# A change to a kernel

A Trainium2 kernel in raw Bass. Each change is traced through the code before it is run; then its result is given, and at the end why.

## The inputs

The reference program's inputs, by name, type and shape:

~~~text
x: float32 [32, 64, 256]
ctx_1024: float32 [32, 1601, 256]
L0_xattn_Wq: float32 [256, 256]
L0_xattn_Wk: float32 [256, 256]
L0_xattn_Wv: float32 [256, 256]
L0_attn_Wq: float32 [256, 64]
L0_attn_Wk: float32 [256, 64]
L0_attn_Wv: float32 [256, 256]
L0_ffn_w1: float32 [1024, 256]
L0_ffn_conv_w: float32 [1024, 1, 3]
L0_ffn_conv_b: float32 [1024]
L0_ffn_w2: float32 [256, 1024]
L1_xattn_W_kv: float32 [256, 512]
L1_xattn_W_q: float32 [256, 256]
L1_xattn_W_proj: float32 [256, 256]
L1_xattn_b_proj: float32 [256]
L1_attn_Wq: float32 [16, 16, 16]
L1_attn_Wk: float32 [16, 16, 16]
L1_attn_Wv: float32 [16, 16, 16]
L1_attn_W_O: float32 [256, 256]
L1_ffn_router_w: float32 [8, 256]
L1_ffn_gate_w: float32 [8, 1024, 256]
L1_ffn_up_w: float32 [8, 1024, 256]
L1_ffn_down_w: float32 [8, 256, 1024]
~~~

## The kernel

This version passes the check below. Parts that the changes do not touch are left out, as marked.

~~~python
from contextlib import ExitStack
import concourse.bass as bass
from concourse import mybir
ALU = mybir.AluOpType
ACT = mybir.ActivationFunctionType
F32 = mybir.dt.float32
F32R = mybir.dt.float32r
I32 = mybir.dt.int32
BF16 = mybir.dt.bfloat16
AX = mybir.AxisListType.X
P = 128
B, S, D = 32, 64, 256
NK = 1601
NKP = NK + 1
TILES = B * S // P
KT = D // P
KEY_TILES = -(-NK // P)
LAST_KEYS = NK - (KEY_TILES - 1) * P
HEADS, HD = 16, 16
PAIRS = HEADS // 2
HPT = P // HD
HID = 1024
HT = HID // P
EXPERTS = 8
CHUNK = 512
CHUNKS = B * S // CHUNK
TPC = CHUNK // P
BPC = CHUNK // S
UJ = HT // 2
UW = 2 * KT * UJ * P + UJ * D
UP_GATE = 2 * KT * UJ * P
SLOT_TILE = 256
SUBS = SLOT_TILE // P
SLOT_TILES = (2 * B * S - EXPERTS) // SLOT_TILE + EXPERTS
UNITS = 2 * SLOT_TILES
ROW = D + 4
RAWS = 3
TOKEN_BUFS = 3
VW = HD + 1
EPS = 1e-5
MASKED = -1e30
MAGIC = 12582912.0
KEY_CHUNKS = [(c, min(512, NK - c)) for c in range(0, NK, 512)]
HALF = NKP // 2 + NKP // 2 % 2
MAX_CHUNKS = [(0, 512), (512, HALF - 512), (HALF, 512), (HALF + 512, NKP - HALF - 512)]
PROJ_CHUNKS = [(0, HALF - 400), (HALF - 400, 400), (HALF, 400), (HALF + 400, NKP - HALF - 400)]
CTX_PARTS = 2
MAX_UNITS = 2 * PAIRS
K_PIECES = [("k", o, c) for o in range(KT) for c in range(len(PROJ_CHUNKS))]
V_PIECES = [("v", t, min(t + 2, KEY_TILES)) for t in range(0, KEY_TILES, 2)]
PIECES = K_PIECES + V_PIECES
PIECE_AFTER = (0, 2, 3, 4, 5, 7, 9, 10, 12, 13, 15)
CTX_STEPS = (1, 2, 6, 7)
PROBS = 3
QUARTERS = 4
HPQ = HEADS // QUARTERS
WEIGHTS = dict(sq=64, sk=64, sv=D, cq=D, hq=P, hk=P, hv=P, router=EXPERTS)
A_WEIGHTS = ("sq", "sk", "sv")
def at_head(h):
    return (2 * (h // 4 % 2) + h // 8) * 4 * S + h % 4 * S
def keys_of(t):
    return P if t < KEY_TILES - 1 else LAST_KEYS
class Tally:
    def __init__(self, **per):
        self.base, self.done, self.trip, self.per = 0, 0, None, per
        self.rate = 0
    def up(self, n=1):
        self.done += n
        return self.now()
    def now(self, less=0):
        fixed = self.base + self.done - less
        return fixed if self.trip is None else self.trip * self.rate + fixed
    def enter(self, phase, trip, first=0):
        self.rate = self.per.get(phase, 0)
        self.base, self.done, self.trip = self.base + self.done - first * self.rate, 0, trip
    def leave(self, phase, trips, first=0):
        assert self.done == self.rate, (phase, self.done, self.rate)
        self.base, self.done, self.trip = self.base + (first + trips) * self.rate, 0, None
def build(nc, io, out):
    ctx = ExitStack()
    with ctx:
        def sb(name, shape, dt=F32):
            return ctx.enter_context(nc.sbuf_tensor(name, shape, dt))
        def sem(name):
            return ctx.enter_context(nc.semaphore(name))
# ... lines 86 to 101 left out
        small = sb("small", [P, 96])
        onesb = sb("onesb", [P, P], BF16)
        head_of = sb("head_of", [P, HPT])
        causal = sb("causal", [P, P])
        cat = sb("cat", [P, D])
# ... lines 107 to 113 left out
        def scope():
            held = ExitStack()
            return held, lambda name, shape, dt=F32: held.enter_context(nc.sbuf_tensor(name, shape, dt))
# ... lines 117 to 164 left out
        sideB = sb_b("sideB", [P, 3584])
# ... lines 166 to 191 left out
        PS = ctx.enter_context(nc.psum_tensor("PS", [P, 8 * 512], F32))
        slots_d = nc.dram_tensor("slots_d", (SLOT_TILES * SLOT_TILE, ROW), F32).ap()
        sum_d = nc.dram_tensor("sum_d", (B * S + SLOT_TILE, D), F32).ap()
        def bank(n, width=512, rows=slice(0, P), at=0):
            return PS[rows, 512 * n + at:512 * n + at + width]
        ctxTv = ctxT[:, :, :].rearrange("p b (k n) -> p b k n", k=KT)
# ... lines 198 to 215 left out
        diag = big[:, 640:1152].rearrange("p (k t) -> p k t", k=TPC)
        rowscale = big[:, 1152:1664]
        hpad = [work[:, 0, 600 * n:600 * n + BPC * (S + 2)].rearrange("p (b t) -> p b t", b=BPC) for n in range(3)]
        hacc = [work[:, 1, 512 * n:512 * n + 512] for n in range(2)]
        hmax = big[:, 1664:2176]
        qT = sideB[:, 0:256].rearrange("p (k t) -> p k t", k=KT)
        sqT = sideB[:, 256:512].rearrange("p (k t) -> p k t", k=KT)
        skT = sideB[:, 512:768].rearrange("p (k t) -> p k t", k=KT)
        s4 = [sideB[:, 768 + 512 * n:1280 + 512 * n].rearrange("p (h t) -> p h t", h=HPQ) for n in range(2)]
        skbd = [sideB[:, 1792 + 512 * n:2304 + 512 * n].rearrange("p (h t) -> p h t", h=HPQ) for n in range(2)]
        v4 = sideB[:, 2816:3072]
        p4T = sideB[:, 3072:3584].rearrange("p (h t) -> p h t", h=HPQ)
        k_raw = [sideB[:, 768 + 512 * n:1280 + 512 * n] for n in range(2)]
        wkv_raw = probs[:, 0, :]
        def vals_of(n, t):
            all_of = vals[:, n, 0:KEY_TILES * HEADS * VW].rearrange("p (t h d) -> p t h d", h=HEADS, d=VW)
            return all_of[:, t, :, :]
        s4_max = small[:, 40:44]
        s4_nmax = [small[:, 44 + 4 * n:48 + 4 * n] for n in range(2)]
        s4_sum = [small[:, 52 + 4 * n:56 + 4 * n] for n in range(2)]
        s4_inv = [small[:, 60 + 4 * n:64 + 4 * n] for n in range(2)]
        logits, rp, ro1, ro2, rc = (rt[:, P * n:P * n + P].rearrange("p (t e) -> p t e", e=EXPERTS) for n in range(5))
        def unit_parts(m):
            gate, up = (m[:, KT * UJ * P * n:KT * UJ * P * (n + 1)].rearrange("p (k h) -> p k h", k=KT) for n in range(2))
            return gate, up, m[:, 2 * KT * UJ * P:UW].rearrange("p (j n) -> p j n", j=UJ)
        S_ = {n: sem(n) for n in """
            first_in weights_in consts_ready ctxT_in ctxN_in ctxB_in wkv_in out_stored
            vec_step pool_step ln_var ln_rstd xn_ready xn_ps xnT_ready xs_ready xs_ps xsT_ready
            fold_ps fold_ready tern_sum tern_ps
            qk_ps qk_ready scores_ps nmax_ready probsA_ready pT_ps pT_ready av_ps att_ready attT_ps attT_ready outA_ps x_done
            qkv_ps qkv_ready ss_ps snmax_ready sp_ready spT_ps spT_ready so_ps
            xq_ready xqT_ps xqT_ready diag_ready rows_ps rows_ready h_ps h_scaled conv_mid conv_done silu_done odd_scaled
            hmax_ready hmaxT_ps hq_ready o_ps
            wkv_hi_ready wkv_lo_ready ctx_hi_ready ctx_lo_ready proj_ps k_raw_ready k_hi_ready k_lo_ready v_ready mx_ps mx_red m8_ready m8T_ps shift_ready
            qB_ps qB_ready q_hi_ready q_lo_ready qbd_hi_ready qbd_lo_ready sc_ps pr_ready pv_done sums_ready den_ps cp_zero cp_in ones_ready attn_ready
            po_ps sqkv_ps sqkv_ready skbd_ready s4_ps s4_masked p4_ready p4T_ps p4T_ready o4_ps cat_ready wo_ps
            logits_ps logits_sb gates_ready rexp_in rexp_out rsum_ready rsum_ps
            ids_ready mask_ready ranks_ps slots_ready experts_ready pads_in x_spread sum_in tile0_in tile1_in tile2_in raw0_in raw1_in raw2_in
            xgT_ps xg_hi_ready xg_lo_ready wide_hi wide_lo down_hi down_lo
            g_ps u_ps silu_g_ready hidden_ready h_hi_ready h_lo_ready down_ps eo_ready added
# ... lines 256 to 258 left out
        NCONST = 22
# ... lines 260 to 268 left out
        FIRST_IN = 16 * len(first_loads)
        WEIGHTS_IN = 16 * len(loads)
        XDONE_A = 2 * TILES
        XDONE_F = XDONE_A + TILES
        XDONE_B = XDONE_F + 3 * TILES
        XNT_READY_B = 3 * TILES
        @block.sync
        def _(sp):
            for dst, src in first_loads:
                sp.dma_start(dst, src).then_inc(s.first_in, 16)
            def pair_of(src, i):
                return src[bass.ds(2 * i, 2), :, :].rearrange("b p n -> p b n")
# ... lines 281 to 293 left out
            for h in range(HEADS):
                g, j = divmod(h, 4)
                sp.dma_start(w_cp4[32 * j:32 * j + HD, g, :], io["w_cp"][h % HPT * HD:h % HPT * HD + HD, h // HPT, :]).then_inc(s.cp_in, 16)
            for a in range(KT):
                if a:
# ... lines 299 to 304 left out
            for k in range(SUBS):
                sp.dma_start(slots_d.rearrange("(i s p) c -> s p i c", s=SUBS, p=P)[k],
                             pad_rows[:, k, None, :].broadcast_to([P, SLOT_TILES, ROW])).then_inc(s.pads_in, 16)
            with sp.Fori(1, B) as n:
                for a in range(KT):
# ... lines 310 to 314 left out
            def load_tile(i):
                if i >= TOKEN_BUFS:
                    sp.wait_ge(s.xgT_ps, i - TOKEN_BUFS + 1)
                    sp.wait_ge(s.added, 16 * SUBS * (i - TOKEN_BUFS + 1))
                sp.dma_start(xg[i % TOKEN_BUFS][:, :, :], slots_d[i * SLOT_TILE:(i + 1) * SLOT_TILE, :].rearrange("(s p) c -> p s c", p=P))\
                  .then_inc((s.tile0_in, s.tile1_in, s.tile2_in)[i % TOKEN_BUFS], 16)
            def load_unit(u, first):
                if u >= RAWS:
                    sp.wait_ge(s.wide_lo, u - RAWS + 1)
                    sp.wait_ge(s.down_lo, u - RAWS + 1)
                sp.dma_start(unit_raw[u % RAWS][:, :], io["experts"][bass.ds(first + u % 2, 1), :, :].rearrange("e p n -> (e p) n"))\
                  .then_inc((s.raw0_in, s.raw1_in, s.raw2_in)[u % RAWS], 16)
# ... lines 327 to 343 left out
        def _(g):
# ... lines 345 to 348 left out
            g.memset(onesb[:, :], 1.0).then_inc(s.consts_ready, 1)
            g.memset(head_of[:, :], 1.0).then_inc(s.consts_ready, 1)
            g.memset(causal[:, :], 0.0).then_inc(s.consts_ready, 1)
            g.memset(neghalf[:, :], -0.5).then_inc(s.consts_ready, 1)
            g.memset(eps[:, :], EPS).then_inc(s.consts_ready, 1)
# ... lines 354 to 358 left out
            g.affine_select(out=ident[:, :], in_=ident[:, :], compare_op=ALU.not_equal, fill=1.0, base=0,
                            pattern=[[-1, P]], channel_multiplier=1).then_inc(s.consts_ready, 1)
            g.affine_select(out=head_of[:, :], in_=head_of[:, :], compare_op=ALU.is_ge, fill=0.0, base=0,
                            pattern=[[-HD, HPT]], channel_multiplier=1).then_inc(s.consts_ready, 1)
            g.affine_select(out=causal[:, :], in_=causal[:, :], compare_op=ALU.is_ge, fill=MASKED, base=0,
                            pattern=[[-1, P]], channel_multiplier=1).then_inc(s.consts_ready, 1)
            g.wait_ge(s.consts_ready, 20)
            g.affine_select(out=head_of[:, :], in_=head_of[:, :], compare_op=ALU.is_ge, fill=0.0, base=HD - 1,
                            pattern=[[HD, HPT]], channel_multiplier=-1).then_inc(s.consts_ready, 1)
            g.wait_ge(s.consts_ready, 21)
            g.memset(causal[S:P, 0:S], MASKED).then_inc(s.consts_ready, 1)
            g.wait_ge(s.consts_ready, NCONST)
            g.memset(w_cp4[:, :, :], 0.0).then_inc(s.cp_zero, 1)
            g.memset(spread[:, :, :], 0.0).then_inc(s.cp_zero, 1)
            g.wait_ge(s.cp_zero, 2)
            for j in range(4):
                g.affine_select(out=spread[:, j, :], in_=spread[:, j, :], compare_op=ALU.not_equal, fill=1.0, base=-(32 * j + HD),
                                pattern=[[0, 32]], channel_multiplier=1).then_inc(s.cp_zero, 1)
            g.memset(below[:, :], 1.0).then_inc(s.ids_ready, 1)
            g.memset(pad_rows[:, :, :], 0.0).then_inc(s.ids_ready, 1)
            g.wait_ge(s.ids_ready, 2)
            g.affine_select(out=below[:, :], in_=below[:, :], compare_op=ALU.is_gt, fill=0.0, base=0,
# ... lines 381 to 383 left out
            def rsqrt(mv=mv, rstd=rstd):
                g.wait_ge(s.ln_var, var.up())
                g.tensor_tensor(rstd[:, 0:1], mv[:, 1:2], eps[:, :], ALU.add).then_inc(s.pool_step, 1)
                g.wait_ge(s.pool_step, step.up())
                g.tensor_tensor(rstd[:, 1:2], rstd[:, 0:1], neghalf[:, :], ALU.pow).then_inc(s.ln_rstd, 1)
            def rsqrt_tiles(mv, rstd, tiles):
                g.wait_ge(s.ln_var, var.up(tiles))
                g.tensor_tensor(rstd[:, 0, :], mv[:, :, 1], eps[:, 0:1].broadcast_to([P, tiles]), ALU.add).then_inc(s.pool_step, 1)
                g.wait_ge(s.pool_step, step.up())
                g.tensor_tensor(rstd[:, 1, :], rstd[:, 0, :], neghalf[:, 0:1].broadcast_to([P, tiles]), ALU.pow).then_inc(s.ln_rstd, 1)
            def enter(phase, i, first=0):
                for t in (step, var):
                    t.enter(phase, i, first)
            def leave(phase, n, first=0):
                for t in (step, var):
                    t.leave(phase, n, first)
# ... lines 400 to 433 left out
            def split_keys(n):
                for p, (_, a, chunk) in enumerate(K_PIECES):
                    c, width = PROJ_CHUNKS[chunk]
                    g.wait_ge(s.k_hi_ready, kp.up())
                    g.tensor_tensor(k_lo[:, n, a, c:c + width], k_raw[p % 2][:, 0:width], k_hi[:, n, a, c:c + width].bitcast(F32),
                                    ALU.subtract).then_inc(s.k_lo_ready, 1)
            def split_ctx(part):
                a, half = divmod(part, CTX_PARTS)
                cols = slice(half * (NKP // CTX_PARTS), (half + 1) * (NKP // CTX_PARTS))
                g.wait_ge(s.ctx_hi_ready, ctp.up())
                g.tensor_tensor(ctx_lo[:, a, cols], ctx_raw[:, cols], ctx_hi[:, a, cols].bitcast(F32), ALU.subtract).then_inc(s.ctx_lo_ready, 1)
            def spread_queries(b):
                for to, part, done in ((qbd_hi, q_hi[:, :, :].bitcast(F32), s.qbd_hi_ready), (qbd_lo, q_lo[:, :, :], s.qbd_lo_ready)):
                    g.tensor_tensor(to[:, b, :, :].rearrange("p a (h q) -> p a h q", h=HPT),
                                    part[:, :, None, b * S:b * S + S].broadcast_to([P, KT, HPT, S]),
                                    head_of[:, None, :, None].broadcast_to([P, KT, HPT, S]), ALU.mult).then_inc(done, 1)
            def split_queries():
                g.wait_ge(s.q_hi_ready, qb.up())
                g.tensor_tensor(q_lo[:, :, :].rearrange("p k t -> p (k t)"), qT.rearrange("p k t -> p (k t)"),
                                q_hi[:, :, :].bitcast(F32).rearrange("p k t -> p (k t)"), ALU.subtract).then_inc(s.q_lo_ready, 1)
                g.wait_ge(s.q_lo_ready, qb.now())
            def spread_keys(q):
                a, h = divmod(q * HPQ, HPT)
                if q >= 2:
                    g.wait_ge(s.s4_ps, s4p.up())
                g.tensor_tensor(skbd[q % 2], skT[:, a, None, :].broadcast_to([P, HPQ, P]),
                                head_of[:, h:h + HPQ, None].broadcast_to([P, HPQ, P]), ALU.mult).then_inc(s.skbd_ready, 1)
            def pool_pair(first, last):
                if not first:
                    g.wait_ge(s.sc_ps, scp.now())
                spread_queries(1)
                split_keys(1)
                if not first:
                    rsqrt()
                if not last:
                    split_ctx(0)
                    split_ctx(1)
                if not first:
                    g.wait_ge(s.sqkv_ready, sqk.up(3))
                    for q in range(3):
                        spread_keys(q)
                if not last:
                    split_ctx(2)
                    split_ctx(3)
                if not first:
                    spread_keys(3)
                    s4p.up(2)
                if not last:
                    split_keys(0)
                    split_ctx(0)
                    split_ctx(1)
                    rsqrt()
                    split_ctx(2)
                    split_ctx(3)
                    split_queries()
                    g.wait_ge(s.sc_ps, scp.now() + KEY_TILES)
                    spread_queries(0)
                scp.up(2 * KEY_TILES)
# ... lines 492 to 531 left out
            def add_tile(i):
                g.wait_ge(s.eo_ready, (i + 1) * SUBS)
                if i == 0:
                    g.wait_ge(s.sum_in, 16)
                else:
                    g.wait_ge(s.added, 16 * SUBS * i)
                for k in range(SUBS):
                    g.indirect_dma_start(sum_d[:, :], bass.IndirectOffsetOnAxis(ap=xg[i % TOKEN_BUFS][:, k, D:D + 1].bitcast(I32), axis=0),
                                         scaled[i % 2][:, k, :], None, compute_op=ALU.add).then_inc(s.added, 16)
# ... lines 541 to 543 left out
        def _(act):
# ... lines 545 to 550 left out
            T = {k: Tally(**v) for k, v in names.items()}
            def enter(phase, i, first=0):
                for t in T.values():
                    t.enter(phase, i, first)
            def leave(phase, n, first=0):
                for t in T.values():
                    t.leave(phase, n, first)
            def copy_xnT(at=0):
                act.wait_ge(s.xn_ps, T["xn_ps"].up())
                act.copy(xnT[:, :, :].rearrange("p k t -> p (k t)"), bank(at, 256)).then_inc(s.xnT_ready, 1)
# ... lines 561 to 566 left out
            def copy_qkT():
                act.wait_ge(s.qk_ps, T["qk_ps"].up())
                act.copy(qkT.rearrange("p k t -> p (k t)"), bank(0, 256, at=256)).then_inc(s.qk_ready, 1)
            def copy_xsT():
                act.wait_ge(s.xs_ps, T["xs_ps"].up())
                act.copy(xsT.rearrange("p k t -> p (k t)"), bank(1, 256)).then_inc(s.xsT_ready, 1)
            def copy_qkv():
                act.wait_ge(s.qkv_ps, T["qkv"].up())
                act.copy(qk_s, bank(1, 256, slice(0, 64), 256)).then_inc(s.qkv_ready, 1)
                act.copy(v_s, bank(2, 256)).then_inc(s.qkv_ready, 1)
            def exp_s():
                act.wait_ge(s.snmax_ready, T["snmax"].up())
                act.activation(p_s, s_s, ACT.Exp, bias=small[:, 5:6], scale=1 / 8,
                               accum_out=small[:, 6:7]).then_inc(s.sp_ready, 1)
            def copy_pT_s():
                act.wait_ge(s.spT_ps, T["spT"].up())
                act.copy(pT_s, bank(1, P)).then_inc(s.spT_ready, 1)
            def act_pair_a(first, last):
                if not first:
# ... lines 586 to 626 left out
            def evac(piece, n):
# ... lines 628 to 638 left out
                elif b - a == 2:
                    act.copy(vals_of(n, slice(a, b))[:, :, :, 0:HD], bank(at).rearrange("p (t h d) -> p t h d", h=HEADS, d=HD)).then_inc(s.v_ready, 1)
                else:
                    act.copy(vals_of(n, a)[0:LAST_KEYS, :, 0:HD], bank(at, D, slice(0, LAST_KEYS)).rearrange("p (h d) -> p h d", d=HD)).then_inc(s.v_ready, 1)
            def round_ctx(part):
                a, half = divmod(part, CTX_PARTS)
                cols = slice(half * (NKP // CTX_PARTS), (half + 1) * (NKP // CTX_PARTS))
                if half == 0:
                    act.wait_ge(s.ctxB_in, T["ctx"].up(16))
                act.copy(ctx_hi[:, a, cols], ctx_raw[:, cols]).then_inc(s.ctx_hi_ready, 1)
            pieces_evac = [0]
            def finish(g):
                if g == 2:
                    copy_xnT(7)
                if g == 3:
                    act.wait_ge(s.sqkv_ps, T["sqkv"].up())
                    act.copy(sqT.rearrange("p k t -> p (k t)"), bank(7, 256)).then_inc(s.sqkv_ready, 1)
                    act.copy(skT.rearrange("p k t -> p (k t)"), bank(7, 256, at=256)).then_inc(s.sqkv_ready, 1)
                    act.copy(v4, bank(6, 256)).then_inc(s.sqkv_ready, 1)
                if g in (5, 7, 9, 11):
                    n = (g - 5) // 2 % 2
                    act.wait_ge(s.s4_masked, T["s4"].up())
                    for k in range(HPQ):
                        act.activation(s4[n][:, k, :], s4[n][:, k, :], ACT.Exp, bias=s4_nmax[n][:, k:k + 1], scale=HD ** -0.5,
                                       accum_out=s4_sum[n][:, k:k + 1]).then_inc(s.p4_ready, 1)
                if g in (6, 8, 10, 12):
                    act.wait_ge(s.p4T_ps, T["p4T"].up())
                    act.copy(p4T.rearrange("p h t -> p (h t)"), bank(7)).then_inc(s.p4T_ready, 1)
            def prepare(g):
                if g == 19:
                    copy_xnT(7)
                if g == 20:
                    act.wait_ge(s.qB_ps, T["qB"].up())
                    act.mul(qT.rearrange("p k t -> p (k t)"), bank(7, 256), HD ** -0.5).then_inc(s.qB_ready, 1)
                    act.wait_ge(s.qB_ready, T["qmul"].up())
                    act.copy(q_hi[:, :, :].rearrange("p k t -> p (k t)"), qT.rearrange("p k t -> p (k t)")).then_inc(s.q_hi_ready, 1)
            def copy_sums():
                act.wait_ge(s.pv_done, T["pv"].up())
                act.copy(sums_sb[:, :], bank(4, D)).then_inc(s.sums_ready, 1)
# ... lines 678 to 732 left out
            def round_wide(u):
                act.wait_ge((s.raw0_in, s.raw1_in, s.raw2_in)[u % RAWS], 16 * (u // RAWS + 1))
                if u >= 2:
                    act.wait_ge(s.u_ps, 2 * (u - 1))
                act.copy(unit_hi[u % 2][:, 0:UP_GATE], unit_raw[u % RAWS][:, 0:UP_GATE]).then_inc(s.wide_hi, 1)
            def round_down(u):
                if u >= 2:
                    act.wait_ge(s.down_ps, u - 1)
                act.copy(unit_hi[u % 2][:, UP_GATE:UW], unit_raw[u % RAWS][:, UP_GATE:UW]).then_inc(s.down_hi, 1)
            def round_x(i):
                act.wait_ge(s.xgT_ps, i + 1)
                if i >= 2:
                    act.wait_ge(s.u_ps, 4 * (i - 1))
                act.copy(xT_hi[i % 2][:, :, :].rearrange("p k t -> p (k t)"), bank(6)).then_inc(s.xg_hi_ready, 1)
            def silu_pair(m):
                act.wait_ge(s.g_ps, m + 1)
                if m >= 2:
                    act.wait_ge(s.hidden_ready, m - 1)
                act.activation(silu_g[m % 2][:, :, :].rearrange("p j t -> p (j t)"), bank(m % 2), ACT.Silu).then_inc(s.silu_g_ready, 1)
            def round_hidden(m):
                u, pair = divmod(m, 2)
                act.wait_ge(s.hidden_ready, m + 1)
                if u >= 2:
                    act.wait_ge(s.down_ps, u - 1)
                act.copy(h_hi[u % 2][:, 2 * pair:2 * pair + 2, :], hidden[m % 2][:, :, :]).then_inc(s.h_hi_ready, 1)
# ... lines 758 to 774 left out
        def _(pe):
# ... lines 776 to 783 left out
            T = {k: Tally(**v) for k, v in names.items()}
            def enter(phase, i, first=0):
                for t in T.values():
                    t.enter(phase, i, first)
            def leave(phase, n, first=0):
                for t in T.values():
                    t.leave(phase, n, first)
# ... lines 791 to 801 left out
            def transpose_xn(to=0):
                pe.wait_ge(s.xn_ready, T["xn"].up())
                for k in range(KT):
                    mm = pe.transpose(bank(to, P, at=k * P), xn[:, k * P:k * P + P], ident[:, :])
                mm.then_inc(s.xn_ps, 1)
            def queries_a():
                pe.wait_ge(s.xnT_ready, T["xnT"].up())
                for o in range(KT):
                    for k in range(KT):
                        mm = pe.matmul(bank(0, P, at=256 + o * P), fold[:, k, o * P:o * P + P], xnT[:, k, :], start=k == 0, stop=k == KT - 1)
                mm.then_inc(s.qk_ps, 1)
            def transpose_xs():
                pe.wait_ge(s.xs_ready, T["xs"].up())
                for k in range(KT):
                    mm = pe.transpose(bank(1, P, at=k * P), xs[:, k * P:k * P + P], ident[:, :])
                mm.then_inc(s.xs_ps, 1)
            def project_s():
                pe.wait_ge(s.xsT_ready, T["xsT"].up())
                for n, m in enumerate(("sq", "sk")):
                    for k in range(KT):
                        pe.matmul(bank(1, P, slice(0, 64), 256 + n * P), w[m][:, k, :], xsT[:, k, :], start=k == 0, stop=k == KT - 1)
                for k in range(KT):
                    mm = pe.matmul(bank(2, D), xsT[:, k, :], w["sv"][:, k, :], start=k == 0, stop=k == KT - 1)
                mm.then_inc(s.qkv_ps, 1)
            def scores_s():
                pe.wait_ge(s.qkv_ready, T["qkv"].up(2))
                pe.matmul(bank(3, P), qk_s[:, 0:P], qk_s[:, P:2 * P], start=True, stop=True).then_inc(s.ss_ps, 1)
            def transpose_p_s():
                pe.wait_ge(s.sp_ready, T["sp"].up())
                pe.transpose(bank(1, P), p_s, ident[:, :]).then_inc(s.spT_ps, 1)
            def weigh_s():
                pe.wait_ge(s.spT_ready, T["spT"].up())
                pe.matmul(bank(2, D, at=256), pT_s, v_s, start=True, stop=True).then_inc(s.so_ps, 1)
                T["x_done"].up()
            def pe_pair_a(first, last):
# ... lines 837 to 962 left out
            def maxima(n, u):
                pair, half = divmod(u, 2)
                if u >= 2:
                    pe.wait_ge(s.mx_red, T["mx"].now() + u - 1)
                for c, width in MAX_CHUNKS[2 * half:2 * half + 2]:
                    at = 1024 * ((u + 1) % 2) + c - HALF * half
                    at = PS[:, at:at + width]
                    mm = pe.matmul(at, qbd_hi[:, n, pair // 4, (pair % 4) * P:(pair % 4) * P + P], k_hi[:, n, pair // 4, c:c + width],
                                   start=True, stop=True)
                mm.then_inc(s.mx_ps, 1)
            def weigh(n, t):
                rows = slice(0, keys_of(t))
                pe.wait_ge(s.pr_ready, T["pr"].up())
                for g in range(4):
                    for j in range(4):
                        h = 4 * g + j
                        mine = (t * HEADS + h) * VW
                        mm = pe.matmul(bank(4, S, slice(32 * j, 32 * j + 32), g * S), vals[rows, n, mine:mine + 32],
                                       probs[rows, t % PROBS, at_head(h):at_head(h) + S],
                                       start=t == 0 and g == 0, stop=t == KEY_TILES - 1, skip_group_check=True)
                if t == KEY_TILES - 1:
                    mm.then_inc(s.pv_done, 1)
            def end_batch(n, fin):
                pe.wait_ge(s.sums_ready, T["sums"].up())
                if n == 0 and fin:
                    pe.wait_ge(s.p4T_ready, T["p4T"].now() + 1)
                pe.matmul(bank(7, D), spread[:, :, :].rearrange("p j d -> p (j d)"), sums_sb[:, :], start=True, stop=True).then_inc(s.den_ps, 1)
            def finish(g):
# ... lines 991 to 1003 left out
                            pe.matmul(bank(7, P, at=(2 * n + a) * P), w[m][:, a, :], xnT[:, a, :], start=True, stop=True)
                    for a in range(KT):
                        mm = pe.matmul(bank(6, P, at=a * P), xnT[:, a, :], w["hv"][:, a, :], start=True, stop=True)
                    mm.then_inc(s.sqkv_ps, 1)
                if g in (4, 6, 8, 10):
                    q = (g - 4) // 2
                    if q == 0:
                        pe.wait_ge(s.k_lo_ready, T["k_sb"].now())
                        pe.wait_ge(s.sqkv_ready, T["sqkv"].up(3))
                    else:
                        pe.wait_ge(s.s4_masked, T["s4_masked"].up())
                    pe.wait_ge(s.skbd_ready, T["skbd"].up())
                    pe.matmul(bank(6), sqT[:, q // 2, :], skbd[q % 2].rearrange("p h t -> p (h t)"), start=True, stop=True)\
                      .then_inc(s.s4_ps, 1)
                if g in (6, 8, 10, 12):
                    q = (g - 6) // 2
                    pe.wait_ge(s.p4_ready, T["p4"].up(HPQ))
                    for k in range(HPQ):
                        mm = pe.transpose(bank(7, P, at=k * P), s4[q % 2][:, k, :], ident[:, :])
                    mm.then_inc(s.p4T_ps, 1)
                if g in (7, 9, 11, 13):
                    q = (g - 7) // 2
                    if q:
                        pe.wait_ge(s.cat_ready, T["cat"].up())
                    if q in (0, 3):
                        pe.wait_ge(s.v_ready, T["v_sb"].now())
                    pe.wait_ge(s.p4T_ready, T["p4T"].up())
                    for k in range(HPQ):
                        mm = pe.matmul(bank(5, HD, at=k * HD), p4T[:, k, :], v4[:, (q * HPQ + k) * HD:(q * HPQ + k + 1) * HD], start=True, stop=True)
                    mm.then_inc(s.o4_ps, 1)
                if g == 15:
                    T["s4_masked"].up()
                    pe.wait_ge(s.cat_ready, T["cat"].up())
                    pe.matmul(bank(7, 1), ones[:, :], ones[:, 0:1], start=True, stop=True)
                    catv = cat[:, :].rearrange("p (i r) -> p r i", r=4)
                    for r in range(4):
                        for b in range(2):
                            rows = slice(b * S, b * S + S)
                            mm = pe.matmul(bank(5 + b, D, rows), catv[rows, r, :], wo[rows, r, :], start=r == 0, stop=r == 3)
                    mm.then_inc(s.wo_ps, 1)
                    T["x_done"].up(3)
            def prepare(g):
                if g == 19:
                    transpose_xn(7)
                if g == 20:
                    pe.wait_ge(s.xnT_ready, T["xnT"].up())
                    for o in range(KT):
                        for k in range(KT):
                            mm = pe.matmul(bank(7, P, at=o * P), w["cq"][:, k, o * P:o * P + P], xnT[:, k, :], start=k == 0, stop=k == KT - 1)
                    mm.then_inc(s.qB_ps, 1)
# ... lines 1054 to 1101 left out
            def pe_pair(first, last):
                for n in range(2):
                    pe_batch(n, first, last)
# ... lines 1105 to 1138 left out
            def transpose_tile(i):
                pe.wait_ge((s.tile0_in, s.tile1_in, s.tile2_in)[i % TOKEN_BUFS], 16 * (i // TOKEN_BUFS + 1))
                if i:
                    pe.wait_ge(s.xg_lo_ready, i)
                for k in range(KT):
                    for n in range(SUBS):
                        mm = pe.transpose(bank(6, P, at=k * SLOT_TILE + n * P), xg[i % TOKEN_BUFS][:, n, k * P:k * P + P], ident[:, :])
                mm.then_inc(s.xgT_ps, 1)
# ... lines 1147 to 1190 left out
        def _(v):
# ... lines 1192 to 1198 left out
            T = {k: Tally(**q) for k, q in names.items()}
            def enter(phase, i, first=0):
                for t in T.values():
                    t.enter(phase, i, first)
            def leave(phase, n, first=0):
                for t in T.values():
                    t.leave(phase, n, first)
            def own():
                return T["step"].up()
            def layer_norm(xi):
                moments(xi)
                return normalize(xi)
            def moments(xi, stat=stat, mv=mv):
                v.bn_stats(stat[:, :], xi).then_inc(s.vec_step, 1)
                v.wait_ge(s.vec_step, own())
                v.tensor_copy(carrier_v[:, :], eps[:, :])
                v.bn_aggr(mv[:, :], stat[:, :]).then_inc(s.ln_var, 1)
            def normalize(xi, xn=xn, mv=mv, rstd=rstd):
                v.wait_ge(s.ln_rstd, T["rstd"].up())
                return v.tensor_scalar(xn[:, :], xi, mv[:, 0:1], rstd[:, 1:2], ALU.subtract, ALU.mult)
            def moments_of(tiles, to, mv):
                for k, xk in enumerate(tiles):
                    v.bn_stats(to[:, k, :], xk).then_inc(s.vec_step, 1)
                v.wait_ge(s.vec_step, T["step"].up(len(tiles)))
                v.tensor_copy(carrier_v[:, :], eps[:, :])
                for k in range(len(tiles)):
                    v.bn_aggr(mv[:, k, :], to[:, k, :]).then_inc(s.ln_var, 1)
            def diagonals(at):
                for k in range(TPC):
                    ins = v.tensor_scalar(diag[:, k, :], ident[:, :], small[:, at + k:at + k + 1], None, ALU.mult)
                    if k < TPC - 1:
                        ins.then_inc(s.vec_step, 1)
                T["step"].up(TPC - 1)
                ins.then_inc(s.diag_ready, 1)
            def side_taps(j):
                acc = hacc[j % 2].rearrange("p (b t) -> p b t", b=BPC)
                v.wait_ge(s.conv_mid, T["mid"].up())
                v.scalar_tensor_tensor(acc, hpad[j % 3][:, :, 0:S], convw[:, j, 0:1], acc, ALU.mult, ALU.add).then_inc(s.vec_step, 1)
                v.wait_ge(s.vec_step, own())
                v.scalar_tensor_tensor(acc, hpad[j % 3][:, :, 2:S + 2], convw[:, j, 2:3], acc, ALU.mult, ALU.add).then_inc(s.conv_done, 1)
# ... lines 1239 to 1258 left out
            def tile_of_x(i):
                return x[:, bass.ds(i, 1), :].rearrange("p a n -> p (a n)")
            def norm_s(xi):
                v.wait_ge(s.x_done, T["x_done"].now())
                v.tensor_copy(carrier_v[:, :], eps[:, :])
                moments(xi, stat_s, mv_s)
                normalize(xi, xs, mv_s, rstd_s).then_inc(s.xs_ready, 1)
            def mask_s():
                v.wait_ge(s.ss_ps, T["ss"].up())
                v.tensor_tensor(s_s, bank(3, P), causal[:, :], ALU.add).then_inc(s.vec_step, 1)
                v.wait_ge(s.vec_step, own())
                v.tensor_reduce(small[:, 4:5], s_s, AX, ALU.max).then_inc(s.vec_step, 1)
                v.wait_ge(s.vec_step, own())
                v.tensor_scalar(small[:, 5:6], small[:, 4:5], -1 / 8, None, ALU.mult).then_inc(s.snmax_ready, 1)
            def add_s(xi):
                v.wait_ge(s.sp_ready, T["sp"].up())
                v.reciprocal(small[:, 7:8], small[:, 6:7]).then_inc(s.vec_step, 1)
                v.wait_ge(s.vec_step, own())
                v.wait_ge(s.so_ps, T["so"].up())
                v.scalar_tensor_tensor(xi, bank(2, D, at=256), small[:, 7:8], xi, ALU.mult, ALU.add).then_inc(s.x_done, 1)
                T["x_done"].up()
            def vec_pair_a(before, xi, after):
                if before is not None:
                    norm_s(before)
                v.wait_ge(s.scores_ps, T["scores"].up())
                v.tensor_reduce(small[:, 0:1], PS[:, 2048:2048 + NK], AX, ALU.max).then_inc(s.vec_step, 1)
                v.wait_ge(s.vec_step, own())
                v.tensor_scalar(small[:, 1:2], small[:, 0:1], -1 / 16, None, ALU.mult).then_inc(s.nmax_ready, 1)
                if after is not None:
                    layer_norm(after).then_inc(s.xn_ready, 1)
                for q in range(4):
# ... lines 1290 to 1292 left out
                    else:
                        v.tensor_copy(probsAT[0:LAST_KEYS, 12, :], bank(0, P, slice(0, LAST_KEYS))).then_inc(s.pT_ready, 1)
                if before is not None:
                    mask_s()
# ... lines 1297 to 1381 left out
            def end_batch(b):
                v.wait_ge(s.den_ps, T["den"].up())
                v.reciprocal(inv_sb[:, :], bank(7, D)).then_inc(s.vec_step, 1)
                v.wait_ge(s.vec_step, own())
                v.tensor_tensor(attn4[:, :, b * S:b * S + S], sums_sb[:, :].rearrange("p (g q) -> p g q", g=4),
                                inv_sb[:, :].rearrange("p (g q) -> p g q", g=4), ALU.mult).then_inc(s.attn_ready, 1)
            def maxima(b, first):
                for u in range(MAX_UNITS):
# ... lines 1390 to 1392 left out
                    v.wait_ge(s.mx_ps, T["mx"].up())
                    v.tensor_reduce(mpart[:, pair, half:half + 1], PS[:, at:at + width], AX, ALU.max).then_inc(s.mx_red, 1)
                    if u == 2 and not (first and b == 0):
                        end_batch(1 - b)
                v.wait_ge(s.mx_red, T["mx"].now())
                v.tensor_reduce(m8[:, :, 0:PAIRS], mpart[:, None, :, :].broadcast_to([P, 4, PAIRS, 2]), AX, ALU.max).then_inc(s.m8_ready, 1)
                v.wait_ge(s.m8T_ps, T["m8T"].up())
                v.tensor_scalar(sh8[:, 0, :], bank(2, P), -1.0, None, ALU.mult).then_inc(s.vec_step, 1)
# ... lines 1401 to 1404 left out
                for r in range(2):
                    for part in range(2):
                        rows = slice(64 * r + 32 * part, 64 * r + 32 * part + PAIRS)
                        for a in range(KT):
                            mine = slice(rows.start + 4 * a + 2 * r, rows.start + 4 * a + 2 * r + 2)
                            ins = v.tensor_tensor(shift[rows, a * 256:a * 256 + 256].rearrange("p (h q) -> p h q", h=2),
                                                  sh8[rows, part, None, :].broadcast_to([PAIRS, 2, P]),
                                                  ident[rows, mine, None].broadcast_to([PAIRS, 2, P]), ALU.mult)
                        ins.then_inc(s.shift_ready, 1)
            def finish(g, xi):
# ... lines 1415 to 1420 left out
                    v.tensor_copy(carrier_v[:, :], eps[:, :])
                    moments(xi)
                if g == 1:
                    normalize(xi).then_inc(s.xn_ready, 1)
                if g in (4, 6, 8, 10):
                    q = (g - 4) // 2
                    if q >= 2:
                        v.wait_ge(s.p4T_ps, T["p4T"].up())
                    v.wait_ge(s.s4_ps, T["s4"].up())
                    v.tensor_tensor(s4[q % 2], bank(6).rearrange("p (h t) -> p h t", h=HPQ),
                                    causal[:, None, :].broadcast_to([P, HPQ, P]), ALU.add).then_inc(s.vec_step, 1)
                    v.wait_ge(s.vec_step, own())
                    v.tensor_reduce(s4_max, s4[q % 2], AX, ALU.max).then_inc(s.vec_step, 1)
                    v.wait_ge(s.vec_step, own())
                    v.tensor_scalar(s4_nmax[q % 2], s4_max, -(HD ** -0.5), None, ALU.mult).then_inc(s.s4_masked, 1)
                if g in (7, 9, 11, 13):
                    q = (g - 7) // 2
                    v.wait_ge(s.p4_ready, T["p4"].up(HPQ))
                    v.reciprocal(s4_inv[q % 2], s4_sum[q % 2]).then_inc(s.vec_step, 1)
                    v.wait_ge(s.vec_step, own())
                    v.wait_ge(s.o4_ps, T["o4"].up())
                    v.tensor_tensor(cat[:, q * HPQ * HD:(q + 1) * HPQ * HD].rearrange("p (h e) -> p h e", h=HPQ),
                                    bank(5, HPQ * HD).rearrange("p (h e) -> p h e", h=HPQ),
                                    s4_inv[q % 2][:, :, None].broadcast_to([P, HPQ, HD]), ALU.mult).then_inc(s.cat_ready, 1)
                if g == 15:
                    T["p4T"].up(2)
                    v.wait_ge(s.wo_ps, T["wo"].up())
                    for b in range(2):
                        rows = slice(b * S, b * S + S)
                        v.tensor_tensor(xi[rows, :], bank(5 + b, D, rows), xi[rows, :], ALU.add).then_inc(s.x_done, 1)
                    T["x_done"].up(2)
            def prepare(g, xi):
                if g == 17:
                    moments(xi)
                if g == 18:
                    normalize(xi).then_inc(s.xn_ready, 1)
            def vec_pair(before, after):
                for b in range(2):
                    maxima(b, before is None)
                    for t in range(KEY_TILES):
                        if before is not None:
                            finish(b * KEY_TILES + t, before)
                        if after is not None:
                            prepare(b * KEY_TILES + t, after)
# ... lines 1465 to 1489 left out
            def rows16(at):
                return small[:, at:at + TILES]
            def wide(a):
                return a[:, :, None].broadcast_to([P, TILES, EXPERTS])
# ... lines 1494 to 1498 left out
            def first_of_largest(p, largest, hot):
                v.tensor_reduce(largest, p, AX, ALU.max).then_inc(s.vec_step, 1)
                v.wait_ge(s.vec_step, own())
                v.tensor_tensor(rc, p, wide(largest), ALU.is_equal).then_inc(s.vec_step, 1)
                v.wait_ge(s.vec_step, own())
                v.tensor_tensor(rc, rc, ranks, ALU.mult).then_inc(s.vec_step, 1)
                v.wait_ge(s.vec_step, own())
                v.tensor_reduce(rows16(32), rc, AX, ALU.max).then_inc(s.vec_step, 1)
                v.wait_ge(s.vec_step, own())
                v.tensor_tensor(hot, rc, wide(rows16(32)), ALU.is_equal).then_inc(s.vec_step, 1)
                v.wait_ge(s.vec_step, own())
# ... lines 1510 to 1547 left out
            v.tensor_tensor(past[:, 1:EXPERTS, :], ends[:, 0:EXPERTS - 1, None].broadcast_to([P, EXPERTS - 1, SLOT_TILES]),
                            tile_no[:, None, :].broadcast_to([P, EXPERTS - 1, SLOT_TILES]), ALU.is_le).then_inc(s.vec_step, 1)
            v.wait_ge(s.vec_step, T["step"].up(2))
            v.tensor_scalar(base, base, float(SLOT_TILE), None, ALU.mult).then_inc(s.vec_step, 1)
            v.tensor_reduce(expert_f[:, :], past[:, 1:EXPERTS, :].rearrange("p e i -> p i e"), AX, ALU.add).then_inc(s.vec_step, 1)
            v.wait_ge(s.vec_step, T["step"].up(2))
            v.tensor_scalar(expert_u[:, :], expert_f[:, :], 2.0, None, ALU.mult).then_inc(s.experts_ready, 1)
            v.tensor_tensor(tot_et[:, :, :], tot_et[:, :, :], base[:, :, None].broadcast_to([P, EXPERTS, TILES]), ALU.add).then_inc(s.vec_step, 1)
            v.wait_ge(s.vec_step, own())
            v.tensor_tensor(place[:, :, :], bank(3, P, at=P).rearrange("p (t e) -> p t e", e=EXPERTS),
# ... lines 1558 to 1573 left out
            v.wait_ge(s.vec_step, own())
            v.tensor_tensor(chosen[:, :, :], chosen[:, :, :], rsmall[:, 32:40, None].broadcast_to([P, EXPERTS, SLOT_TILES]), ALU.mult).then_inc(s.vec_step, 1)
            v.wait_ge(s.vec_step, own())
            v.tensor_reduce(tile_gate[:, :], chosen[:, :, :].rearrange("p e i -> p i e"), AX, ALU.add).then_inc(s.gates_ready, 1)
            v.wait_ge(s.gates_ready, 1)
            def rest_of_x(i):
                v.wait_ge(s.xg_hi_ready, i + 1)
                v.tensor_tensor(xT_lo[i % 2][:, :, :].rearrange("p k t -> p (k t)"), bank(6),
                                xT_hi[i % 2][:, :, :].bitcast(F32).rearrange("p k t -> p (k t)"), ALU.subtract).then_inc(s.xg_lo_ready, 1)
            def make_hidden(m):
                v.wait_ge(s.silu_g_ready, m + 1)
                v.wait_ge(s.u_ps, m + 1)
                if m >= 2:
                    v.wait_ge(s.h_lo_ready, m - 1)
                v.tensor_tensor(hidden[m % 2][:, :, :].rearrange("p j t -> p (j t)"), bank(2 + m % 2),
                                silu_g[m % 2][:, :, :].rearrange("p j t -> p (j t)"), ALU.mult).then_inc(s.hidden_ready, 1)
            def rest_of_hidden(m):
                u, pair = divmod(m, 2)
                v.wait_ge(s.h_hi_ready, m + 1)
                v.tensor_tensor(h_lo[u % 2][:, 2 * pair:2 * pair + 2, :], hidden[m % 2][:, :, :],
                                h_hi[u % 2][:, 2 * pair:2 * pair + 2, :].bitcast(F32), ALU.subtract).then_inc(s.h_lo_ready, 1)
            def rest_of_wide(u):
                v.wait_ge(s.wide_hi, u + 1)
                v.tensor_tensor(unit_lo[u % 2][:, 0:UP_GATE], unit_raw[u % RAWS][:, 0:UP_GATE],
                                unit_hi[u % 2][:, 0:UP_GATE].bitcast(F32), ALU.subtract).then_inc(s.wide_lo, 1)
            def rest_of_down(u):
                v.wait_ge(s.down_hi, u + 1)
                v.tensor_tensor(unit_lo[u % 2][:, UP_GATE:UW], unit_raw[u % RAWS][:, UP_GATE:UW],
                                unit_hi[u % 2][:, UP_GATE:UW].bitcast(F32), ALU.subtract).then_inc(s.down_lo, 1)
            def scale_output(i):
                v.wait_ge(s.down_ps, 2 * i + 2)
                if i >= 2:
                    v.wait_ge(s.added, 16 * SUBS * (i - 1))
                for n in range(SUBS):
                    v.tensor_scalar(scaled[i % 2][:, n, :], bank(4 + n, D), tile_gate[:, i:i + 1], None, ALU.mult).then_inc(s.eo_ready, 1)
# ... lines 1609 to 1625 left out
def kernel(**inputs):
# ... lines 1627 to 1631 left out
    def rows(m):
        return np.ascontiguousarray(m.reshape(-1, P, m.shape[-1]).transpose(1, 0, 2))
    def by_head(m):
        out = np.zeros((P, KT, P), m.dtype)
        for h in range(HEADS):
            r = (h % HPT) * HD
            out[r:r + HD, h // HPT, r:r + HD] = m[h]
        return out
# ... lines 1640 to 1644 left out
    ctxN = ctxN.reshape(B, KEY_TILES, P, D).transpose(0, 2, 1, 3)
    def unit(e, half):
        mine = slice(half * HID // 2, (half + 1) * HID // 2)
        three = a["L1_ffn_gate_w"][e, mine].T, a["L1_ffn_up_w"][e, mine].T, a["L1_ffn_down_w"][e, :, mine].T
        return np.concatenate([rows(m).reshape(P, -1) for m in three], axis=1)
# ... lines 1650 to 1667 left out
    for name, m in arrays.items():
        fed[f"in_{name}"] = np.ascontiguousarray(m)
        io[name] = nc.dram_tensor(f"in_{name}", m.shape, mb.dt.from_np(m.dtype), kind="ExternalInput").ap()
    out = nc.dram_tensor("out", (P, TILES, D), F32, kind="ExternalOutput").ap()
# ... lines 1672 to 1675 left out
~~~

## The check

Each version is built for the chip and then run in the instruction-level simulator with its race detector on. The run must end, and the outputs must be finite and agree with the reference within bounds. A version can fail by a data race, a semaphore race, a deadlock, NaN or inf, wrong values, a read of memory that it has not written, or a refusal by the build. The simulator fills memory that was never written with NaN and refuses most reads of bytes that still belong to an earlier tile. The race detector takes semaphore waits and drains, with what follows from them, as order. Queue order serves between TensorE's matmuls and transposes, except in the row-tile case below; on another engine it does not order a compute instruction's write after an earlier compute instruction's read, whatever the distance. It also counts as data races, when nothing orders them, two engines on one PSUM bank and 32-partition quadrant, reads included; two matmuls from different row tiles of one tiling mode into one bank and quadrant; and two Pool instructions in which different Q7 cores both read or both write the same 16 partitions, the cores being counted from each operand's start partition. A wait on an engine's compute instruction covers its earlier compute instructions. Most reads of SBUF or PSUM bytes last written under another tensor's name are refused, padding included.

## Change 1, to the kernel above

~~~diff
--- before.py
+++ after.py
@@ -222,7 +222,7 @@
         sqT = sideB[:, 256:512].rearrange("p (k t) -> p k t", k=KT)
         skT = sideB[:, 512:768].rearrange("p (k t) -> p k t", k=KT)
         s4 = [sideB[:, 768 + 512 * n:1280 + 512 * n].rearrange("p (h t) -> p h t", h=HPQ) for n in range(2)]
-        skbd = [sideB[:, 1792 + 512 * n:2304 + 512 * n].rearrange("p (h t) -> p h t", h=HPQ) for n in range(2)]
+        skbd = [sideB[:, 2304 + 256 * n:2560 + 256 * n].rearrange("p (h t) -> p h t", h=2) for n in range(2)]
         v4 = sideB[:, 2816:3072]
         p4T = sideB[:, 3072:3584].rearrange("p (h t) -> p h t", h=HPQ)
         k_raw = [sideB[:, 768 + 512 * n:1280 + 512 * n] for n in range(2)]
@@ -230,6 +230,12 @@
         def vals_of(n, t):
             all_of = vals[:, n, 0:KEY_TILES * HEADS * VW].rearrange("p (t h d) -> p t h d", h=HEADS, d=VW)
             return all_of[:, t, :, :]
+        tile_head = small[:, 88:92]
+        def head_in(q, k):
+            return HPT * (q // 2) + 4 * (k // 2) + 2 * (q % 2) + k % 2
+        def cat_of(q):
+            half = cat[:, q // 2 * HPT * HD:(q // 2 + 1) * HPT * HD]
+            return half.rearrange("p (r q h e) -> p r q h e", r=2, q=2, e=HD)[:, :, q % 2, :, :]
         s4_max = small[:, 40:44]
         s4_nmax = [small[:, 44 + 4 * n:48 + 4 * n] for n in range(2)]
         s4_sum = [small[:, 52 + 4 * n:56 + 4 * n] for n in range(2)]
@@ -243,7 +249,7 @@
             vec_step pool_step ln_var ln_rstd xn_ready xn_ps xnT_ready xs_ready xs_ps xsT_ready
             fold_ps fold_ready tern_sum tern_ps
             qk_ps qk_ready scores_ps nmax_ready probsA_ready pT_ps pT_ready av_ps att_ready attT_ps attT_ready outA_ps x_done
-            qkv_ps qkv_ready ss_ps snmax_ready sp_ready spT_ps spT_ready so_ps
+            tile_head_ready qkv_ps qkv_ready ss_ps snmax_ready sp_ready spT_ps spT_ready so_ps
             xq_ready xqT_ps xqT_ready diag_ready rows_ps rows_ready h_ps h_scaled conv_mid conv_done silu_done odd_scaled
             hmax_ready hmaxT_ps hq_ready o_ps
             wkv_hi_ready wkv_lo_ready ctx_hi_ready ctx_lo_ready proj_ps k_raw_ready k_hi_ready k_lo_ready v_ready mx_ps mx_red m8_ready m8T_ps shift_ready
@@ -368,6 +374,7 @@
             g.wait_ge(s.consts_ready, 21)
             g.memset(causal[S:P, 0:S], MASKED).then_inc(s.consts_ready, 1)
             g.wait_ge(s.consts_ready, NCONST)
+            g.tensor_tensor(tile_head, head_of[:, 0:4], head_of[:, 4:8], ALU.add).then_inc(s.tile_head_ready, 1)
             g.memset(w_cp4[:, :, :], 0.0).then_inc(s.cp_zero, 1)
             g.memset(spread[:, :, :], 0.0).then_inc(s.cp_zero, 1)
             g.wait_ge(s.cp_zero, 2)
@@ -453,11 +460,11 @@
                                 q_hi[:, :, :].bitcast(F32).rearrange("p k t -> p (k t)"), ALU.subtract).then_inc(s.q_lo_ready, 1)
                 g.wait_ge(s.q_lo_ready, qb.now())
             def spread_keys(q):
-                a, h = divmod(q * HPQ, HPT)
                 if q >= 2:
                     g.wait_ge(s.s4_ps, s4p.up())
-                g.tensor_tensor(skbd[q % 2], skT[:, a, None, :].broadcast_to([P, HPQ, P]),
-                                head_of[:, h:h + HPQ, None].broadcast_to([P, HPQ, P]), ALU.mult).then_inc(s.skbd_ready, 1)
+                g.tensor_tensor(skbd[q % 2], skT[:, q // 2, None, :].broadcast_to([P, 2, P]),
+                                tile_head[:, q % 2 * 2:q % 2 * 2 + 2, None].broadcast_to([P, 2, P]), ALU.mult).then_inc(s.skbd_ready, 1)
+            g.wait_ge(s.tile_head_ready, 1)
             def pool_pair(first, last):
                 if not first:
                     g.wait_ge(s.sc_ps, scp.now())
@@ -1013,8 +1020,11 @@
                     else:
                         pe.wait_ge(s.s4_masked, T["s4_masked"].up())
                     pe.wait_ge(s.skbd_ready, T["skbd"].up())
-                    pe.matmul(bank(6), sqT[:, q // 2, :], skbd[q % 2].rearrange("p h t -> p (h t)"), start=True, stop=True)\
-                      .then_inc(s.s4_ps, 1)
+                    for r in range(2):
+                        part = slice(64 * r, 64 * r + 64)
+                        mm = pe.matmul(bank(5 + r, 2 * P), sqT[part, q // 2, :], skbd[q % 2][part, :, :].rearrange("p h t -> p (h t)"),
+                                       start=True, stop=True, skip_group_check=True)
+                    mm.then_inc(s.s4_ps, 1)
                 if g in (6, 8, 10, 12):
                     q = (g - 6) // 2
                     pe.wait_ge(s.p4_ready, T["p4"].up(HPQ))
@@ -1029,7 +1039,8 @@
                         pe.wait_ge(s.v_ready, T["v_sb"].now())
                     pe.wait_ge(s.p4T_ready, T["p4T"].up())
                     for k in range(HPQ):
-                        mm = pe.matmul(bank(5, HD, at=k * HD), p4T[:, k, :], v4[:, (q * HPQ + k) * HD:(q * HPQ + k + 1) * HD], start=True, stop=True)
+                        mine = head_in(q, k) * HD
+                        mm = pe.matmul(bank(5, HD, at=256 + k * HD), p4T[:, k, :], v4[:, mine:mine + HD], start=True, stop=True)
                     mm.then_inc(s.o4_ps, 1)
                 if g == 15:
                     T["s4_masked"].up()
@@ -1427,8 +1438,8 @@
                     if q >= 2:
                         v.wait_ge(s.p4T_ps, T["p4T"].up())
                     v.wait_ge(s.s4_ps, T["s4"].up())
-                    v.tensor_tensor(s4[q % 2], bank(6).rearrange("p (h t) -> p h t", h=HPQ),
-                                    causal[:, None, :].broadcast_to([P, HPQ, P]), ALU.add).then_inc(s.vec_step, 1)
+                    v.tensor_tensor(s4[q % 2].rearrange("p (r h) t -> p r h t", r=2), PS[:, 512 * 5:512 * 7].rearrange("p (r h t) -> p r h t", r=2, t=P)[:, :, 0:2, :],
+                                    causal[:, None, None, :].broadcast_to([P, 2, 2, P]), ALU.add).then_inc(s.vec_step, 1)
                     v.wait_ge(s.vec_step, own())
                     v.tensor_reduce(s4_max, s4[q % 2], AX, ALU.max).then_inc(s.vec_step, 1)
                     v.wait_ge(s.vec_step, own())
@@ -1439,9 +1450,9 @@
                     v.reciprocal(s4_inv[q % 2], s4_sum[q % 2]).then_inc(s.vec_step, 1)
                     v.wait_ge(s.vec_step, own())
                     v.wait_ge(s.o4_ps, T["o4"].up())
-                    v.tensor_tensor(cat[:, q * HPQ * HD:(q + 1) * HPQ * HD].rearrange("p (h e) -> p h e", h=HPQ),
-                                    bank(5, HPQ * HD).rearrange("p (h e) -> p h e", h=HPQ),
-                                    s4_inv[q % 2][:, :, None].broadcast_to([P, HPQ, HD]), ALU.mult).then_inc(s.cat_ready, 1)
+                    v.tensor_tensor(cat_of(q),
+                                    bank(5, HPQ * HD, at=256).rearrange("p (r h e) -> p r h e", r=2, e=HD),
+                                    s4_inv[q % 2].rearrange("p (r h) -> p r h", r=2)[:, :, :, None].broadcast_to([P, 2, 2, HD]), ALU.mult).then_inc(s.cat_ready, 1)
                 if g == 15:
                     T["p4T"].up(2)
                     v.wait_ge(s.wo_ps, T["wo"].up())
~~~

### Trace

**Step 1. The hunks.**
- `skbd`: two tiles of 256 columns at `sideB` 2304 and 2560, instead of two of 512 at 1792.
- `tile_head` = `small[:, 88:92]`, and helpers `head_in` and `cat_of`.
- A new semaphore `tile_head_ready`.
- Pool: one new `tensor_tensor` fills `tile_head`. `spread_keys` writes 2 head copies, and a wait on `tile_head_ready` stands before `pool_pair`.
- PE scores: one 512-column matmul into bank 6 becomes two K=64 matmuls, into bank 5 columns 0:256 and bank 6 columns 0:256.
- PE outputs: `o4` moves from bank 5 columns 0:64 to 256:320, with heads from `head_in`.
- Vector mask: reads banks 5 and 6 through a 4-D view.
- Vector `cat`: reads bank 5 at 256 and writes `cat_of(q)`.

**Step 2. The `skbd` bytes.** The tiles cover 2304:2560 and 2560:2816. `v4` starts at 2816, and `s4` ends at 1792. Both lie inside the old `skbd` range, so no new neighbour is met.

**Step 3. Is `tile_head` written before it is read?** Its inputs `head_of[:, 0:4]` and `head_of[:, 4:8]` follow `g.wait_ge(s.consts_ready, NCONST)`. Its readers follow `g.wait_ge(s.tile_head_ready, 1)`. Partition p of head h in its 128-row tile gets a one in column h % 4. The other users of `small` 88:92, if any, are not printed.

**Step 4. Head arithmetic.** For q=1, row half r=1 and h=0: rows 64:128 with `tile_head` column 2 select local head 6. `head_in(1, 2)` = 0 + 4 + 2 + 0 = 6. `cat_of(1)` at r=1, h=0 starts at column 64 + 32 = 96 = 6·16. For q=2, k=3: `head_in` = 8 + 4 + 0 + 1 = 13, and `cat_of(2)` at r=1, h=1 is 128 + 64 + 0 + 16 = 208 = 13·16. The values agree.

**Step 5. Operand legality.** The matmul operands start at partition 0 or 64 with K=64, and both sides share the start. Each output is 256 fp32 columns in one bank. The mask has three free dimensions, 2, 2 and 128, and one PSUM input. `cat` has 2, 2 and 16, and one PSUM input. All fit.

**Step 6. Do the two row tiles meet in one bank?** r=0 writes bank 5 and r=1 writes bank 6, so this pair does not collide. The increment sits on the second; the Trainium skill's TensorE page says matmuls complete in program order, so `s4_ps` covers both.

**Step 7. Who else is on bank 5?** Before the change, the scores used bank 6 and `o4` used bank 5, so the mask never read the `o4` bank. Now both pass through bank 5, and the disjoint columns do not help: the Trainium skill's PSUM page makes bank × quadrant the unit of collision, even at disjoint columns. All 128 partitions are involved on each side.

**Step 8. Question: does PE's `o4` for q=0 (g=7) wait for Vector's mask of q=1 (g=6)?**
- PE at g=6: q=1 waits for `s4_masked` at its first count, 1, then writes banks 5 and 6 and increments `s4_ps` to 2. It then transposes q=0 after `p4_ready`.
- Vector at g=6: waits for the second `s4_ps` count, reads banks 5 and 6, and only two instructions later posts `s4_masked` count 2.
- ACT: g=5 waits for `s4_masked` count 1 and does the exponentials of q=0. g=6 waits for `p4T_ps` count 1 and posts `p4T_ready` 1. ACT asks for `s4_masked` count 2 only at g=7, after that.
- PE at g=7, q=0: `if q:` skips `cat_ready`. It waits for `v_ready` (posted by ACT's copies) and for `p4T_ready` 1. Then it writes bank 5 columns 256:320.

The chain behind `p4T_ready` 1 leads back to mask 0, not to mask 1. Vector's bank 5 read for q=1 is therefore unordered with PE's bank 5 write for q=0.

**Step 9. Question: does the score matmul for q=2 (g=8) wait for Vector's `cat` read of q=0 (g=7)?** PE at g=8 waits for `s4_masked` count 2, posted in Vector's `finish(6)`, and for `skbd_ready` count 3. Pool's `spread_keys(2)` waits only on `s4_ps` from q=0. Vector's `finish(7)` reads bank 5 at 256 after `o4_ps`, later in its stream than the mask that posted count 2. PE's first `cat_ready` wait is at g=9, after this write. So the matmul into bank 5 columns 0:256 can run during the `cat` read of bank 5.

**Step 10. The last quarter.** For q=3 at g=10, `s4_masked` count 3 comes from Vector's `finish(8)`, which covers the `cat` read of q=0. The `cat` read of q=1 is in `finish(9)`, and PE waits for it only at g=11. The same gap recurs.

**Step 11. Could other waits close these gaps?** Between finishes PE runs `weigh`, whose wait is on `pr_ready`. Part of `pe_batch` and the lines that post `pr_ready` are left out. In the printed `vec_pair`, Vector's work inside the t loop is only `finish` and `prepare`. From its mask of q=1 to its `cat` of q=0, the printed posts are `vec_step`, `s4_masked` and `cat_ready`. PE's printed waits on the latter two are those counted above. The bank use of the projection pieces is not printed and is not needed here.

**Step 12. Other ends.** At g=15 PE waits for the last `cat_ready` before writing banks 5 and 6 for `wo`. No wait needs an increment that the change removed: each of `s4_ps`, `skbd_ready`, `o4_ps` and `cat_ready` still rises once per quarter. No deadlock follows.

**Step 13. Weighing.** Addressing, head order and operand rules hold. Sharing bank 5 between scores and outputs leaves PE and Vector unordered on one bank and quadrant, first at `o4` q=0 against the mask of q=1, then at scores q=2 against `cat` q=0. The forecast is a data race by PSUM bank conflict; only a wait in an unseen line could prevent it.

Verdict before the run: it fails with a data race (chance of passing: 6 in 100).

### Result

The version failed with a data race.

~~~text
PsumBankConflict: PSUM bank conflict (core 0): PE WRITE(PS) and the earlier DVE READ(PS) both use PSUM bank 5, partitions 0-31, and nothing orders them: the earlier instruction is DVE instruction #820 and engine PE is only synchronized with DVE instructions through #819.
Prior Instruction I-29091 : DVE TensorTensor wait:S[s4_ps]>=R[DVE_tmp_29088] out=[dt.float32@sideB_set+1280:[[3584, 128], [1, 512]]] in=[dt.float32@PS_set+2560:[[4096, 128], [512, 2], [1, 256]], dt.float32@causal_set:[[128, 128], [0, 2], [0, 2], [1, 128]]] op=AluOpType.add  update:S[vec_step]++1
Current Instruction I-5588 :  PE Matmult wait:S[p4T_ready]>=1 out=[dt.float32@PS_set+2816:[[4096, 128], [1, 16]]] in=[dt.float32@sideB_set+2816:[[3584, 128], [1, 16]], dt.float32@sideB_set+3072:[[3584, 128], [1, 128]]] start_tensor_calc=True stop_tensor_calc=True tile_size=(128, 128) tile_position=(0, 0) 
~~~

## Trying a fix

Step 8 found it: DVE #820 is the q=1 mask reading bank 5 at 2560, and PE's write at 2816 is `o4` for q=0, ordered only through #819. Later outputs need their masks too; steps 9 and 10 name the reverse gap, mended here as well.

~~~diff
--- before.py
+++ after.py
@@ -1021,4 +1021,6 @@
                         pe.wait_ge(s.s4_masked, T["s4_masked"].up())
                     pe.wait_ge(s.skbd_ready, T["skbd"].up())
+                    if q >= 2:
+                        pe.wait_ge(s.cat_ready, T["cat"].now() + 1)
                     for r in range(2):
                         part = slice(64 * r, 64 * r + 64)
@@ -1040,4 +1042,6 @@
                     pe.wait_ge(s.p4T_ready, T["p4T"].up())
                     for k in range(HPQ):
+                        if k == 0:
+                            pe.wait_ge(s.s4_masked, T["s4_masked"].now() + 1)
                         mine = head_in(q, k) * HD
                         mm = pe.matmul(bank(5, HD, at=256 + k * HD), p4T[:, k, :], v4[:, mine:mine + HD], start=True, stop=True)
~~~

Outputs at g=7, 9, 11 and 13 wait for `s4_masked` counts 2, 3, 4 and 4; scores at g=8 and 10 wait for `cat_ready` counts 1 and 2. All come from earlier Vector finishes, so no cycle forms, and `now()` leaves the tallies unchanged. The score at g=4 is covered by `sqkv_ready`, posted after ACT's earlier copies. The remaining risk is unseen users of bank 5 or of `small` 88:92, hidden behind the first fault. Chance of passing: 85 in 100.

The patched version passed the check.

The pass confirms that the added waits order the bank 5 accesses and complete without deadlock; the patched version was not run on a chip. The patch cures the fault. It gives up two overlaps on PE: outputs with the next mask, and scores with the `cat` read. No run tested the `cat_ready` hunk alone. At g=13 the added `s4_masked` wait repeats count 4. The forecast's claim for g=4 rests on ACT's order, partly left out.

## Why change 1 failed

The deciding rule is in the Trainium skill's PSUM page: a TensorE write and a VectorE access to one bank and quadrant at the same time collide, even at disjoint columns. Before the change the scores used bank 6 alone, so no mask read the bank of `o4`, and the waits that PE lacks now were not needed. The page describes error 1004 and wrong read data, so a run on a chip can go wrong when the two overlap.

The trace in hindsight. Step 8 decided it, and it holds: it named this pair and the missing wait. The result settles step 11's doubt for that pair: no left-out wait orders it. Steps 9 and 10 named a second gap, scores for q=2 and q=3 against the `cat` reads of q=0 and q=1. The failing run stopped before it could report that gap, and the patched version closes it together with the first, so no run shows it by itself. Step 3 left other users of `small` columns 88:92 open; the patched version keeps `tile_head` there, and its run reported no fault.

To carry over. When a change moves matmul outputs into a PSUM bank that another stage already uses, list every access of TensorE, VectorE and ScalarE to that bank, and check that semaphore waits, directly or through a chain, order each pair from two different engines that share a 32-partition quadrant, since disjoint columns do not separate them.
